# A change to a kernel

A Trainium2 kernel in raw Bass. Each change is traced through the code before it is run; then its result is given, and at the end why.

## The inputs

The reference program's inputs, by name, type and shape:

~~~text
x: float32 [12500, 256]
src: int32 [200000]
dst: int32 [200000]
L0_gnn_W: float32 [256, 256]
L0_gnn_att_src: float32 [4, 64]
L0_gnn_att_dst: float32 [4, 64]
L0_gnn_bias: float32 [256]
L0_gnn_ln_gamma: float32 [256]
L0_gnn_ln_beta: float32 [256]
L0_mix_w_norm1: float32 [256]
L0_mix_w_qkv: float32 [256, 768]
L0_mix_w_out: float32 [256, 256]
L0_mix_b_out: float32 [256]
L0_mix_w_norm2: float32 [256]
L0_ffn_gamma: float32 [256]
L0_ffn_beta: float32 [256]
L0_ffn_Wr: float32 [256, 8]
L0_ffn_br: float32 [8]
L0_ffn_W1: float32 [8, 256, 512]
L0_ffn_b1: float32 [8, 512]
L0_ffn_W2: float32 [8, 512, 256]
L0_ffn_b2: float32 [8, 256]
~~~

## The kernel

This version passes the check below. Parts that the changes do not touch are left out, as marked.

~~~python
import math
from contextlib import ExitStack, contextmanager
import concourse.bass as bass
from concourse import mybir
P = 128
N = 12500
D = 256
E = 200000
TILES = (N + P - 1) // P
TAIL = N - (TILES - 1) * P
NP = TILES * P
GH = 4
# ... lines 13 to 16 left out
SUM = D + GH
ROW = D + 2 * GH
WIDE = D + 4 * GH
G = 4
SPAN = G * P
SUPERS = -(-E // SPAN)
RING = 6
TURN = RING * G
TURNS = -(-SUPERS // RING)
COLS = TURNS * TURN
WINDOWS = TILES
PAIRS = SUPERS + WINDOWS - 1
PAIR_RING = 8
PAIR_HEAD = PAIR_RING
MSGS = 4
# ... lines 32 to 37 stand in the diff
assert all(x * INVERSE >> INVERSE_BITS == x // RING for x in range(SUPERS))
assert PAIRS % PAIR_RING == 0 and PAIRS <= 512 and SUPERS <= 512
EPART = 125
ECOL = E // EPART
NO_NODE = (1 << 15) - 1
CHUNK = 7
CHUNKS = TILES // CHUNK
X_RING = 4
R_RING = 4
assert CHUNKS * CHUNK == TILES and CHUNKS % 2 == 0
SPREAD = 50.0
FAR = 1e30
EXPERTS = 8
HID = 512
HC = HID // P
# ... lines 53 to 58 left out
ROW_RING = 3
# ... lines 60 to 70 left out
RMAX = bass.bass_isa.ReduceOp.max
class Store:
    pass
def allocate(nc, ctx):
    def sb(name, shape, dt=F32):
        return ctx.enter_context(nc.sbuf_tensor(name, shape, dt))
# ... lines 77 to 86 left out
    s.turned = nc.dram_tensor("turned", [CHUNKS * P, CHUNK * D], F32).ap()
# ... lines 88 to 100 left out
    s.ident = sb("ident", [P, P])
# ... lines 102 to 109 left out
    before = nc.snapshot_sems()
# ... lines 111 to 128 left out
def from_item(eng, sem, n, first, value):
    if not isinstance(n, int) or n >= first:
        eng.wait_ge(sem, value)
def fixed(eng, value):
    return value if isinstance(value, int) else eng.snap(value)
# ... lines 134 to 148 left out
def project(nc, s, x, src_table, dst_row, dst, W, att_src, att_dst, gat_bias, w_norm1, w_qkv):
    with ExitStack() as ctx:
        def sb(name, shape, dt=F32):
            return ctx.enter_context(nc.sbuf_tensor(name, shape, dt))
        def psum(name, shape):
            return ctx.enter_context(nc.psum_tensor(name, shape, F32))
        def sem(name):
            return nc.alloc_semaphore(name=name)
# ... lines 157 to 215 left out
        with nc.Block() as block:
            @block.sync
            def _(sp):
                def load(c):
                    full = min((c + 1) * CHUNK, TILES - 1) - c * CHUNK
                    if c >= X_RING:
                        sp.wait_ge(r_ready, (c - X_RING + 1) * CHUNK)
                        sp.wait_ge(stats_done, (c - X_RING + 1) * CHUNK)
                    sp.dma_start(x_in[:, c % X_RING, 0:full, :],
                                 x[c * CHUNK * P:(c * CHUNK + full) * P, :].rearrange("(t p) d -> p t d", p=P)).then_inc(x_loaded[c % X_RING], 16)
                def store(c):
                    sp.wait_ge(rT_ready, (c + 1) * CHUNK)
                    sp.dma_start(s.turned[c * P:(c + 1) * P, :], rT[:, c % 2, :, :].rearrange("p t d -> p (t d)")).then_inc(turned_stored[c % 2], 16)
# ... lines 229 to 232 left out
                load(0)
# ... lines 234 to 237 left out
                for c in range(1, X_RING):
                    load(c)
# ... lines 240 to 249 left out
                for c in range(CHUNKS):
                    if c + X_RING < CHUNKS:
                        load(c + X_RING)
# ... lines 253 to 257 left out
            def _(g):
                g.memset(s.ident[:, :], 0.0).then_inc(ident_set, 1)
                g.wait_ge(ident_set, 1)
                g.affine_select(out=s.ident[:, :], in_=s.ident[:, :], compare_op=ALU.not_equal, fill=1.0,
# ... lines 262 to 280 left out
                while step:
# ... lines 282 to 286 left out
                    g.indirect_dma_start(found[:, :], None, dst_rows,
                                         bass.IndirectOffsetOnAxis(ap=probe[:, :], axis=0)).then_inc(probed, 16)
# ... lines 289 to 403 left out
            def _(act):
# ... lines 405 to 410 left out
                def copy_rT(t):
# ... lines 412 to 416 left out
                    act.activation(rT[:, c % 2, t % CHUNK, :], ps_t[:, t % 2, 0:D], ACT.Copy).then_inc(rT_ready, 1)
                def columns(t):
                    act.wait_ge(h_ready, t + 1)
                    act.activation(s.sums[:, t, D:ROW], ps_h[:, t % 2, D:ROW], ACT.Copy, scale=h_scale[:, t:t + 1]).then_inc(cols_ready, 1)
                    act.activation(s.scores[:, t, :].rearrange("p (a h) -> p a h", a=2),
                                   ps_h[:, t % 2, D:WIDE].rearrange("p (a b) -> p a b", a=2)[:, :, 0:GH],
                                   ACT.Copy, scale=h_scale[:, t:t + 1]).then_inc(cols_ready, 1)
# ... lines 424 to 443 left out
            def _(pe):
                pe.wait_ge(ident_set, 2)
                def transpose_r(t):
# ... lines 447 to 449 left out
                    for c in range(C):
                        mm = pe.transpose(ps_t[:, t % 2, c * P:(c + 1) * P], r[:, t % R_RING, c * P:(c + 1) * P], s.ident[:, :])
                    mm.then_inc(rT_psum, 1)
                def project_h(t):
# ... lines 454 to 459 left out
                    for c in range(C):
                        mm = pe.matmul(ps_h[:, t % 2, 0:WIDE], rT[:, t // CHUNK % 2, t % CHUNK, c * P:(c + 1) * P], w_ext[:, c, :],
                                       start=(c == 0), stop=(c == C - 1))
                    mm.then_inc(h_psum, 1)
                in_turn([transpose_r, project_h], [0, 2], TILES)
def check_inputs(nc, s, plan):
    with ExitStack() as ctx:
        def sb(name, shape, dt=F32):
            return ctx.enter_context(nc.sbuf_tensor(name, shape, dt))
# ... lines 469 to 494 left out
def faulty(eng, s, k):
    return eng.value_load(s.fault[0:1, k:k + 1], min_val=0, max_val=1)
def sort_by_window(nc, s, dst_table):
    with ExitStack() as ctx:
        def sb(name, shape, dt=F32):
            return ctx.enter_context(nc.sbuf_tensor(name, shape, dt))
        def sem(name):
            return nc.alloc_semaphore(name=name)
# ... lines 503 to 505 left out
        window = sb("j_window", [P, COLS])
        before = sb("j_before", [P, P])
        hot = sb("j_hot", [P, P])
# ... lines 509 to 522 left out
        ps_rank = ctx.enter_context(nc.psum_tensor("j_ps_rank", [P, 512], F32))
        ps_count = ctx.enter_context(nc.psum_tensor("j_ps_count", [P, 512], F32))
# ... lines 525 to 527 left out
        hot_ready = sem("j_hot_ready")
# ... lines 529 to 533 left out
        with nc.Block() as block:
# ... lines 535 to 540 left out
            def _(g):
                with g.If(faulty(g, s, 0) != 0):
# ... lines 543 to 546 left out
                    with g.Fori(0, COLS // 2) as i:
                        for u in range(2):
                            g.wait_ge(placed, i * 2 + (u + 1))
                            g.sem_inc(s.wait_seen, 1)
                            g.indirect_dma_start(s.src_placed, bass.IndirectOffsetOnAxis(ap=entry_i[:, :], axis=0),
                                                 src_now[:, :], None).then_inc(scattered[u], 16)
                            g.indirect_dma_start(s.dst_placed, bass.IndirectOffsetOnAxis(ap=pos_i[:, :], axis=0),
# ... lines 554 to 560 left out
            def _(pe):
                with pe.If(faulty(pe, s, 0) != 0):
                    with pe.Fori(0, COLS) as c:
                        pe.wait_ge(hot_ready, c + 1)
                        pe.matmul(ps_count[:, 0:P], s.ones[:, :], hot[:, :], start=True, stop=True).then_inc(counted, 1)
                    pe.wait_ge(masked, 2)
                    with pe.Fori(0, COLS) as c:
                        pe.wait_ge(hot_ready, c + (COLS + 1))
                        pe.matmul(ps_count[:, 0:P], s.ones[:, :], hot[:, :], start=True, stop=True)
                        pe.matmul(ps_rank[:, 0:P], before[:, :], hot[:, :], start=True, stop=True).then_inc(counted, 1)
            @block.vector
            def _(v):
                with v.If(faulty(v, s, 0) != 0):
# ... lines 574 to 578 left out
                    v.tensor_scalar(window[:, :], window_i[:, :], float(P - 1), None, ALU.min).then_inc(step, 1)
                    v.wait_ge(step, 4)
                    def one_hot(c):
                        v.tensor_scalar(hot[:, :], s.row_iota[:, :], window[:, bass.ds(c, 1)], None, ALU.is_equal).then_inc(hot_ready, 1)
# ... lines 583 to 591 left out
                    v.tensor_tensor(own[:, :], start[:, 1:P + 1], s.ident[:, :], ALU.mult).then_inc(step, 1)
# ... lines 593 to 597 left out
                    def place_chunk(c, u, turn, n):
                        one_hot(c)
                        from_item(v, scattered[1 - u], c, 1, turn * 32 + 32 * u)
                        v.tensor_copy(src_now[:, :], every_src[:, bass.ds(c, 1)]).then_inc(placed_parts, 1)
                        v.tensor_copy(dst_now[:, :], every_dst[:, bass.ds(c, 1)]).then_inc(placed_parts, 1)
# ... lines 603 to 605 left out
                        v.tensor_tensor(own[:, :], place[:, :], hot[:, :], ALU.mult).then_inc(step, 1)
# ... lines 607 to 627 left out
def plan_pairs(nc, s, plan):
    with ExitStack() as ctx:
        def sb(name, shape, dt=F32):
            return ctx.enter_context(nc.sbuf_tensor(name, shape, dt))
        def sem(name):
            return nc.alloc_semaphore(name=name)
# ... lines 634 to 637 left out
        after = sb("after", [P, PAIRS])
# ... lines 639 to 642 left out
        ps_window = ctx.enter_context(nc.psum_tensor("plan_ps_window", [P, 512], F32))
        ps_crossed = ctx.enter_context(nc.psum_tensor("plan_ps_crossed", [P, 512], F32))
# ... lines 645 to 651 left out
        with nc.Block() as block:
            @block.sync
            def _(sp):
# ... lines 655 to 661 left out
                sp.dma_start(plan.entry[:, :], s.entry_dram.rearrange("(p c) -> p c", c=PAIR_RING * ENTRY)).then_inc(packed, 16)
                sp.dma_start(plan.window[:, :], s.window_dram.rearrange("(p c) -> p c", c=PAIR_RING)).then_inc(packed, 16)
                sp.dma_start(plan.pairs_before[:, :], s.before_dram.rearrange("(p c) -> p c", c=PAIR_RING)).then_inc(packed, 16)
                sp.wait_ge(packed, 48)
            @block.gpsimd
            def _(g):
                g.wait_ge(plan.index_in[0], 16)
                for q in range(EARLY):
                    for k in range(G):
                        g.indirect_dma_start(plan.rows[:, q, k, :], None, s.node_rows,
                                             bass.IndirectOffsetOnAxis(ap=plan.index[:, 0, q * G + k:q * G + k + 1], axis=0)).then_inc(plan.rows_in[q], 16)
            @block.tensor
            def _(pe):
                pe.wait_ge(masks, 2)
                pe.matmul(ps_window[:, 0:PAIRS], s.ones[0:WINDOWS, :], after[0:WINDOWS, :], start=True, stop=True)
                pe.matmul(ps_crossed[:, 0:SUPERS + 1], s.ones[0:WINDOWS, :], crossed[0:WINDOWS, :], start=True, stop=True).then_inc(counted, 1)
# ... lines 678 to 710 left out
def shift_by_target(nc, s, plan):
    with ExitStack() as ctx:
        def sb(name, shape, dt=F32):
            return ctx.enter_context(nc.sbuf_tensor(name, shape, dt))
        def sem(name):
            return nc.alloc_semaphore(name=name)
        index = sb("l_index", [P, G], I32)
        targets = sb("l_targets", [P, SPAN], I16)
        rows = sb("l_rows", [P, G, ROW])
        away = sb("l_away", [P, G, P])
        wide = sb("l_wide", [P, G, GH, P])
        reach = sb("l_reach", [P, G, GH, P])
        best = sb("l_best", [P, GH, G])
        best_of = sb("l_best_of", [P, GH])
        peaks = sb("l_peaks", [P, TILES, GH])
        ps_wide = ctx.enter_context(nc.psum_tensor("l_ps_wide", [P, G, 512], F32))
# ... lines 727 to 730 left out
        turned = sem("l_turned")
        folded = sem("l_folded")
        STEPS = 3 + 2 * G
        with nc.Block() as block:
            @block.sync
            def _(sp):
                with sp.If(faulty(sp, s, 1) != 0):
                    table = s.src_table.rearrange("(p c) o -> p (c o)", p=P)
                    with sp.Fori(0, PAIRS) as n:
                        past = sp.value_load(plan.entry_row[0:1, bass.ds(n, 1), 2], min_val=1, max_val=SUPERS)
                        sp.wait_ge(folded, n + 1)
                        sp.dma_start(index[:, :], table[:, bass.ds(past * G - G, G)]).then_inc(edges_in, 16)
                        sp.dma_start(targets[:, :], s.dst_row[bass.ds(past * SPAN - SPAN, SPAN), :].rearrange("n o -> (n o)").partition_broadcast(P))\
                          .then_inc(edges_in, 16)
            @block.gpsimd
            def _(g):
                with g.If(faulty(g, s, 1) != 0):
                    with g.Fori(0, PAIRS) as n:
                        g.wait_ge(edges_in, n * 32 + 32)
                        g.sem_inc(s.wait_seen, 1)
                        for k in range(G):
                            g.indirect_dma_start(rows[:, k, :], None, s.node_rows,
                                                 bass.IndirectOffsetOnAxis(ap=index[:, k:k + 1], axis=0)).then_inc(rows_in, 16)
            @block.tensor
            def _(pe):
                with pe.If(faulty(pe, s, 1) != 0):
                    with pe.Fori(0, PAIRS) as n:
                        pe.wait_ge(wide_ready, n + 1)
                        for k in range(G):
                            for h in range(GH):
                                mm = pe.matmul(ps_wide[:, k, h * P:(h + 1) * P], wide[:, k, h, :], s.ident[:, :], start=True, stop=True)
                        mm.then_inc(turned, 1)
            @block.vector
            def _(v):
                with v.If(faulty(v, s, 1) != 0):
                    v.tensor_copy(peaks[:, :, :], s.scores[:, :, 0:GH]).then_inc(folded, 1)
                    with v.Fori(0, PAIRS) as n:
                        w = v.value_load(plan.window_row[0:1, bass.ds(n, 1)], min_val=0, max_val=WINDOWS - 1)
# ... lines 769 to 771 left out
                        v.tensor_scalar(away[:, :, :], targets[:, :].rearrange("p (g n) -> p g n", g=G), plan.node_id[:, bass.ds(n, 1)], -1.0,
                                        ALU.is_equal, ALU.add).then_inc(step, 1)
                        v.wait_ge(rows_in, n * (16 * G) + 16 * G)
                        v.tensor_copy(wide[:, :, :, :],
                                      rows[:, :, D:D + GH].unsqueeze(3).to_broadcast([P, G, GH, P])).then_inc(wide_ready, 1)
                        v.wait_ge(step, m + 1)
                        v.tensor_scalar(away[:, :, :], away[:, :, :], FAR, None, ALU.mult).then_inc(step, 1)
                        v.wait_ge(turned, n + 1)
                        v.wait_ge(step, m + 2)
                        for k in range(G):
                            v.tensor_tensor(reach[:, k, :, :], ps_wide[:, k, :].rearrange("p (h n) -> p h n", h=GH),
                                            away[:, k, :].unsqueeze(1).to_broadcast([P, GH, P]), ALU.add).then_inc(step, 1)
                        v.wait_ge(step, m + (2 + G))
                        for k in range(G):
                            v.tensor_reduce(best[:, :, k:k + 1], reach[:, k, :, :], AX.X, ALU.max).then_inc(step, 1)
                        v.wait_ge(step, m + (2 + 2 * G))
                        v.tensor_reduce(best_of[:, :], best[:, :, :], AX.X, ALU.max).then_inc(step, 1)
                        v.wait_ge(step, m + (3 + 2 * G))
                        mine = peaks[:, bass.ds(w, 1), :].rearrange("p t h -> p (t h)")
# ... lines 791 to 806 left out
    return at
KV_AT = {KV_FIRST + 7 * t // 3: t for t in range(TILES)}
MIX_AT = paced()
assert len(MIX_AT) == TILES
assert len(MIX_AT) == TILES
def attend_edges(nc, s, plan, x, w_out, b_out, out):
    with ExitStack() as ctx:
        def sb(name, shape, dt=F32):
            return ctx.enter_context(nc.sbuf_tensor(name, shape, dt))
        def sem(name):
# ... lines 817 to 823 stand in the diff
        hot = sb("hot", [P, MSGS, SPAN])
        e1 = sb("e1", [P, 2, G, 2 * GH])
        e2 = sb("e2", [P, 2, G, 2 * GH])
        e3 = sb("e3", [P, 2, G, GH])
        e4 = sb("e4", [P, 2, G, GH])
        msg = sb("msg", [P, MSGS, G, SUM])
        blank = sb("c_blank", [P, 1, XW])
        area = sb("area", [P, 10 * D])
        values = sb("values", [P, 2, C, P + 1])
        wo = sb("wo", [P, C, D])
        bout = sb("bout", [1, D])
        bout_parts = sb("bout_parts", [1, PARTS, D], BF16)
        ones_h = sb("ones_h", [1, P], BF16)
        z = sb("z", [P, 2, MH])
        rT = area[:, 0:2 * D].rearrange("p (u n) -> p u n", u=2)
        exps = area[:, 2 * D:4 * D]
        keys = area[:, 4 * D:6 * D].rearrange("p (u n) -> p u n", u=2)
        q_out = area[:, 6 * D:8 * D].rearrange("p (u n) -> p u n", u=2)
        q_in = area[:, 0:2 * D].rearrange("p (u n) -> p u n", u=2)
        x_row = area[:, 2 * D:4 * D].rearrange("p (u n) -> p u n", u=2)
        xn = area[:, 4 * D:6 * D].rearrange("p (u n) -> p u n", u=2)
        hh = area[:, 6 * D:8 * D].rearrange("p (u n) -> p u n", u=2)
        heads = area[:, 8 * D:9 * D]
# ... lines 847 to 854 stand in the diff
        ps_q = ctx.enter_context(nc.psum_tensor("ps_q", [P, 512], F32))
        ps_acc = ctx.enter_context(nc.psum_tensor("ps_acc", [P, 512], F32))
        acc = ps_acc[:, 0:C * (P + 1)].rearrange("p (c n) -> p c n", c=C)
        att = ps_acc[:, 0:C * (P + 4)].rearrange("p (c n) -> p c n", c=C)
        ps_turn = ps_q[:, 0:D]
        ps_out = ps_kv[:, 0:D]
        blank_set = sem("c_blank_set")
        blank_stored = sem("c_blank_stored")
        index_in = plan.index_in
        targets_in = [sem(f"c_targets_in{j}") for j in range(RING)]
        rows_in = plan.rows_in
        arrived = sem("c_arrived")
        slot_free = sem("c_slot_free")
# ... lines 868 to 876 stand in the diff
        e_bounded = sem("c_e_bounded")
        w_ready = sem("c_w_ready")
        den_ready = sem("c_den_ready")
        msg_ready = sem("c_msg_ready")
        sum_psum = sem("c_sum_psum")
        sum_added = sem("c_sum_added")
        self_step = sem("c_self_step")
        self_exp = sem("c_self_exp")
        self_set = sem("c_self_set")
# ... lines 886 to 915 left out
        def in_pairs(steps, lag, at=()):
            for n in range(PAIRS + max(lag)):
                for k, step in enumerate(steps):
                    if 0 <= n - lag[k] < PAIRS:
                        step(n - lag[k], (n - lag[k]) % PAIR_RING)
                for table, late, step in at:
                    if n - late in table:
                        step(table[n - late])
        with nc.Block() as block:
            @block.sync
            def _(sp):
                table = s.src_table.rearrange("(p c) o -> p (c o)", p=P)
                def fetch_targets(q):
                    j = q % RING
                    sp.dma_start(targets[:, j, :], s.dst_row[q * SPAN:(q + 1) * SPAN, :].rearrange("n o -> (n o)").partition_broadcast(P))\
# ... lines 931 to 933 left out
                def track(q):
                    j = q % RING
                    turn = q // RING
                    sp.wait_ge(rows_in[j], turn * (16 * G) + 16 * G)
# ... lines 938 to 942 left out
                    weighed = sp.value_load(plan.pairs_before[before // PAIR_RING:before // PAIR_RING + 1, before % PAIR_RING:before % PAIR_RING + 1],
                                            min_val=1, max_val=PAIRS)
# ... lines 945 to 958 left out
            def _(g):
# ... lines 960 to 963 left out
                def gather(q, m, two_turns):
# ... lines 965 to 972 left out
                    for k in range(G):
                        g.indirect_dma_start(rows[:, j, k, :], None, s.node_rows,
                                             bass.IndirectOffsetOnAxis(ap=index[:, b, j * G + k:j * G + k + 1], axis=0)).then_inc(rows_in[j], 16)
                for m in range(EARLY, UNROLL):
                    gather(m, m, 0)
                with g.Fori(1, LOOPS) as i:
                    for m in range(UNROLL):
                        gather(i * UNROLL + m, m, i)
                for q in range(LOOPS * UNROLL, SUPERS):
# ... lines 982 to 988 stand in the diff
                v.wait_ge(table_step, 2)
# ... lines 990 to 996 stand in the diff
                v.wait_ge(self_step, 1)
                v.scalar_tensor_tensor(self_t[:, :, :], self_w[:, :, :], 0.2, self_w[:, :, :], ALU.mult, ALU.max).then_inc(self_step, 1)
                v.wait_ge(self_step, 2)
                v.tensor_tensor(self_w[:, :, :], self_t[:, :, :], s.shift[:, :, GH:2 * GH], ALU.subtract).then_inc(self_step, 1)
                v.wait_ge(self_step, 3)
                v.tensor_scalar(self_t[:, :, :], self_w[:, :, :], 0.0, None, ALU.min).then_inc(self_step, 1)
                v.memset(values[:, :, :, :], 1.0).then_inc(ones_set, 1)
                v.wait_ge(self_exp, 1)
                v.tensor_copy(s.sums[:, :, D:SUM], self_w[:, :, :]).then_inc(self_set, 1)
                windows = [v.alloc_register(f"window{k}") for k in range(PAIR_RING)]
                slots = [v.alloc_register(f"slot{k}") for k in range(4)]
                arrivals = [v.alloc_register(f"arrival{k}") for k in range(2)]
                unused = v.alloc_register("unused")
                needed = v.alloc_register("needed")
                def slot(j):
                    return v.snap(slots[j % 4], min_val=0, max_val=RING - 1)
                def look_up(n, j):
                    v.load([slots[j % 4], windows[j], arrivals[j % 2], unused],
                           plan.entry[n // PAIR_RING:n // PAIR_RING + 1, 4 * j:4 * j + 4])
                def one_hot(n, j):
# ... lines 1017 to 1029 stand in the diff
                    v.wait_ge(tgt_folded, n + 1)
                    v.tensor_tensor(e2[:, j % 2, :, :], rows[:, bass.ds(here, 1), :, D:ROW].rearrange("p j g k -> p (j g) k"),
                                    e1[:, j % 2, :, :], ALU.add).then_inc(scored, 1)
                def leaky(n, j):
                    v.wait_ge(scored, n + 1)
                    v.tensor_tensor(e3[:, j % 2, :, :], e2[:, j % 2, :, 0:GH], e2[:, j % 2, :, GH:2 * GH], ALU.max).then_inc(e_ready, 1)
                def weigh(n, j):
                    here = slot(j)
                    v.wait_ge(w_ready, n + 1)
                    m = msg[:, j % MSGS, :, :]
                    v.tensor_tensor(m[:, :, 0:D].rearrange("p g (h f) -> p g h f", h=GH),
                                    rows[:, bass.ds(here, 1), :, 0:D].rearrange("p j g (h f) -> p (j g) h f", h=GH),
                                    ps_w[:, 0:G * GH].rearrange("p (g h) -> p g h", g=G).unsqueeze(3).to_broadcast([P, G, GH, GF]), ALU.mult).then_inc(msg_ready, 1)
# ... lines 1043 to 1046 left out
                def add_sum(n, j):
                    w = v.snap(windows[j], min_val=0, max_val=WINDOWS - 1)
                    v.wait_ge(self_set, 1 + min(n + 1, TILES))
                    v.wait_ge(sum_psum, n + 1)
                    from_item(v, sum_added, n, 1, n)
                    dest = s.sums[:, bass.ds(w, 1), 0:SUM].rearrange("p t d -> p (t d)")
# ... lines 1053 to 1061 left out
                def keep_kv(t):
# ... lines 1063 to 1068 left out
                    for q in range(PARTS):
                        v.tensor_copy(bout_parts[:, q, :], bout[:, :]).then_inc(bias_split, 1)
                        if q + 1 < PARTS:
# ... lines 1072 to 1094 left out
                    v.wait_ge(out_psum, t + 1)
                    if t >= 2:
                        v.wait_ge(mixed_stored[u], 16 * (t // 2))
                    v.tensor_tensor(hh[:, u, :], ps_out, xn[:, u, :], ALU.add).then_inc(hh_ready, 1)
                def measure(t):
                    v.wait_ge(hh_ready, t + 1)
                    v.bn_stats(s.mix_stats[:, t, :], hh[:, t % 2, :]).then_inc(s.mix_stat, 1)
                in_pairs([own_row, one_hot, fold, add_sum, score, leaky, weigh, look_up], [0, 1, 2, 6, 2, 2, 3, 0],
                         [(KV_AT, 3, elu), (KV_AT, 6, keep_kv), (MIX_AT, 2, divide), (MIX_AT, 5, add_xn), (MIX_AT, 5, measure)])
# ... lines 1104 to 1112 stand in the diff
                def weights(n, j):
                    act.wait_ge(e_bounded, n + 1)
                    from_item(act, sum_psum, n, MSGS, n - (MSGS - 1))
                    act.activation(msg[:, j % MSGS, :, D:SUM], e4[:, j % 2, :, :], ACT.Exp, scale=-1.0).then_inc(den_ready, 1)
                    from_item(act, msg_ready, n, 1, n)
                    act.activation(ps_w[:, 0:G * GH].rearrange("p (g h) -> p g h", g=G), e4[:, j % 2, :, :], ACT.Exp, scale=-1.0).then_inc(w_ready, 1)
                def load_rT(t):
                    c, i = t // CHUNK, t % CHUNK
                    if t >= 2:
                        act.wait_ge(kv_psum, t - 1)
                    act.dma_start(rT[:, t % 2, :], s.turned[c * P:(c + 1) * P, i * D:(i + 1) * D]).then_inc(rT_in[t % 2], 16)
                def exponents(t):
# ... lines 1125 to 1133 left out
                    act.activation(values[:, u, :, 0:P], ps_kv[:, D:2 * D].rearrange("p (c n) -> p c n", c=C), ACT.Copy).then_inc(v_ready, 1)
                    if t == TILES - 1:
                        act.activation(values[:, u, :, P:P + 1], s.valid[:, t:t + 1].unsqueeze(2).to_broadcast([P, C, 1]), ACT.Copy).then_inc(v_ready, 1)
# ... lines 1137 to 1162 left out
                    act.dma_start(s.residual[t * P:(t + 1) * P, :], xn[:, t % 2, :]).then_inc(xn_stored[t % 2], 16)
                def copy_headsT(t):
                    act.wait_ge(headsT_psum, t + 1)
                    if t >= 1:
                        act.wait_ge(out_psum, t)
                    act.activation(headsT, ps_turn, ACT.Copy).then_inc(headsT_ready, 1)
                def store_hh(t):
                    act.wait_ge(hh_ready, t + 1)
                    act.dma_start(s.mixed[t * P:(t + 1) * P, :], hh[:, t % 2, :]).then_inc(mixed_stored[t % 2], 16)
# ... lines 1172 to 1178 stand in the diff
                          (MIX_AT, -3, load_mix), (MIX_AT, 0, normalise), (MIX_AT, 2, store_xn), (MIX_AT, 3, copy_headsT),
                          (MIX_AT, 6, store_hh)])
                act.wait_ge(blank_stored, 16)
                for u in range(2):
                    act.wait_ge(xn_stored[u], 16 * (TILES // 2))
# ... lines 1184 to 1207 stand in the diff
                    pe.wait_ge(hot_ready, n + 1)
                    from_item(pe, sum_added, n, 2, n - 1)
                    for k in range(G):
                        mm = pe.matmul(ps_sum[:, j % 2, 0:SUM], hot[:, j % MSGS, k * P:(k + 1) * P], msg[:, j % MSGS, k, :],
                                       start=(k == 0), stop=(k == G - 1))
                    mm.then_inc(sum_psum, 1)
                def kv_and_q(t):
                    u = t % 2
                    pe.wait_ge(rT_in[u], 16 * (t // 2 + 1))
# ... lines 1217 to 1222 left out
                    for m in range(C):
                        for c in range(C):
                            mm = pe.matmul(ps_q[:, m * P:(m + 1) * P], s.wq[:, c, m * P:(m + 1) * P], rT[:, u, c * P:(c + 1) * P],
                                           start=(c == 0), stop=(c == C - 1))
                    mm.then_inc(kv_psum, 1)
                def accumulate(t):
# ... lines 1229 to 1231 left out
                    for m in range(C):
                        mm = pe.matmul(acc[:, m, :], keys[:, u, m * P:(m + 1) * P], values[:, u, m, :],
                                       start=False, stop=(t == TILES - 1), skip_group_check=True)
                    mm.then_inc(acc_done, 1)
                def attend(t):
# ... lines 1237 to 1240 left out
                    for c in range(C):
                        mm = pe.matmul(ps_acc[:, c * (P + 4):(c + 1) * (P + 4)], q_in[:, u, c * P:(c + 1) * P], s.kv[:, c, :],
                                       start=True, stop=True)
                    mm.then_inc(attended, 1)
                def turn_heads(t):
# ... lines 1246 to 1248 left out
                    for c in range(C):
                        mm = pe.transpose(ps_turn[:, c * P:(c + 1) * P], heads[:, c * P:(c + 1) * P], s.ident[:, :])
                    mm.then_inc(headsT_psum, 1)
                def project_out(t):
                    u = t % 2
                    if t == 0:
                        pe.wait_ge(weights_in, 32)
                        pe.wait_ge(bias_split, 1 + PARTS)
                    if t >= 1:
                        pe.wait_ge(hh_ready, t)
                    for q in range(PARTS):
                        pe.matmul(ps_out, ones_h[:, :], bout_parts[:, q, :], start=(q == 0), stop=False)
                    pe.wait_ge(headsT_ready, t + 1)
                    for c in range(C):
                        mm = pe.matmul(ps_out, headsT[:, c * P:(c + 1) * P], wo[:, c, :], start=False, stop=(c == C - 1))
                    mm.then_inc(out_psum, 1)
# ... lines 1265 to 1271 stand in the diff
    with ExitStack() as ctx:
        def sb(name, shape, dt=F32):
            return ctx.enter_context(nc.sbuf_tensor(name, shape, dt))
        def psum(name, shape):
            return ctx.enter_context(nc.psum_tensor(name, shape, F32))
        def sem(name):
            return nc.alloc_semaphore(name=name)
        GE = [P, CHUNK, EXPERTS]
        xn = sb("f_xn", [P, 2, CHUNK, D])
# ... lines 1281 to 1329 left out
        earlier = sb("f_earlier", [P, P])
# ... lines 1331 to 1390 left out
        with nc.Block() as block:
            @block.sync
            def _(sp):
                def load(c):
                    u = c % 2
                    full = min((c + 1) * CHUNK, TILES - 1) - c * CHUNK
                    if c >= 2:
                        sp.wait_ge(summed, c - 1)
                        sp.wait_ge(joined, c - 1)
                    for table, into in ((s.residual, xn), (s.mixed, hh)):
                        sp.dma_start(into[:, u, :, :], table[c * CHUNK * P:(c + 1) * CHUNK * P, :].rearrange("(t p) d -> p t d", p=P))\
                          .then_inc(loaded[u], 16)
                    sp.dma_start(x_row[:, u, 0:full, :], x[c * CHUNK * P:(c * CHUNK + full) * P, :].rearrange("(t p) d -> p t d", p=P))\
                      .then_inc(loaded[u], 16)
                    if c == CHUNKS - 1:
                        sp.dma_start(x_row[0:TAIL, u, CHUNK - 1, :], x[N - TAIL:N, :]).then_inc(last_loaded, 16)
# ... lines 1407 to 1411 left out
                load(0)
# ... lines 1413 to 1421 left out
                load(1)
                sp.wait_ge(blank_set, 2)
                sp.dma_start(s.expert_in[EXPERTS * CAP:EXPERTS * CAP + P, :], blank[:, :]).then_inc(blank_stored, 16)
                for c in range(CHUNKS):
                    store(c)
                    if c + 2 < CHUNKS:
                        load(c + 2)
# ... lines 1429 to 1437 left out
                for e in range(EXPERTS):
                    row = sp.value_load(end_row[0:1, e:e + 1], min_val=0, max_val=EXPERTS * CAP - P)
                    sp.dma_start(s.expert_in[bass.ds(row, P), :], blank[:, :]).then_inc(tails_stored, 16)
# ... lines 1441 to 1444 left out
            def _(g):
# ... lines 1446 to 1461 left out
                for c in range(CHUNKS):
# ... lines 1463 to 1472 left out
                    for i in range(CHUNK):
                        count = TAIL if c * CHUNK + i == TILES - 1 else P
                        for k in range(2):
                            g.indirect_dma_start(s.expert_in, bass.IndirectOffsetOnAxis(ap=slot[0:count, j, k, i:i + 1], axis=0),
# ... lines 1477 to 1480 left out
            def _(act):
# ... lines 1482 to 1504 left out
                def make_rows(c):
# ... lines 1506 to 1510 left out
                    for i in range(CHUNK + 1):
# ... lines 1512 to 1515 left out
                        if i >= 1:
                            act.wait_ge(rowsT_psum, t)
                            act.activation(rowsT[:, (t - 1) % 2, :, :], ps_t[:, (t - 1) % 2, 0:D].rearrange("p (c n) -> p c n", c=C), ACT.Copy).then_inc(rowsT_ready, 1)
# ... lines 1519 to 1522 left out
            def _(pe):
# ... lines 1524 to 1530 left out
                def turn_rows(c):
                    if c >= 2:
                        pe.wait_ge(logit_read, c - 1)
                    for i in range(CHUNK + 1):
                        t = c * CHUNK + i
                        if i < CHUNK:
# ... lines 1537 to 1539 left out
                            for k in range(C):
                                mm = pe.transpose(ps_t[:, t % 2, k * P:(k + 1) * P], rows[:, c % ROW_RING, i, k * P:(k + 1) * P], s.ident[:, :])
                            mm.then_inc(rowsT_psum, 1)
                        if i >= 1:
                            pe.wait_ge(rowsT_ready, t)
                            for k in range(C):
                                mm = pe.matmul(ps_l[:, c % 2, (i - 1) * EXPERTS:i * EXPERTS], rowsT[:, (t - 1) % 2, k, :], wr[:, k, :],
                                               start=(k == 0), stop=(k == C - 1))
                    mm.then_inc(logit_psum, 1)
                pe.wait_ge(router_set, C)
                for c in range(C):
                    mm = pe.matmul(ps_fold[:, 0:EXPERTS], beta_wide[:, c, :], wr[:, c, :], start=(c == 0), stop=(c == C - 1))
                mm.then_inc(router_psum, 1)
                pe.wait_ge(consts, 8)
                pe.wait_ge(router_set, 2 * C)
                def fold_bias(c):
# ... lines 1556 to 1560 left out
                    for e in range(k * EXPERTS // 2, (k + 1) * EXPERTS // 2):
                        for h in range(HC):
                            for m in range(C):
                                mm = pe.matmul(ps_fold[:, e * HC + h:e * HC + h + 1], s.w1[:, e, m * HID + h * P:m * HID + (h + 1) * P], beta_col[:, m:m + 1],
                                               start=(m == 0), stop=(m == C - 1))
                    mm.then_inc(fold_psum, 1)
# ... lines 1567 to 1792 left out
def flat(table, t, *cols):
    part = table[(slice(None), bass.ds(t, 1)) + cols]
    return part.rearrange("p t d -> p (t d)") if len(part.shape) == 3 else part
def run_experts(nc, s, b2, out):
    with ExitStack() as ctx:
        def sb(name, shape, dt=F32):
            return ctx.enter_context(nc.sbuf_tensor(name, shape, dt))
        def psum(name):
            return ctx.enter_context(nc.psum_tensor(name, [P, 2, 512], F32))
        def sem(name):
            return nc.alloc_semaphore(name=name)
# ... lines 1804 to 1832 left out
        def expert_registers(eng, name):
            experts = [eng.alloc_register(f"{name}_expert{k}") for k in range(EX_RING)]
            def look_up(n, j, turn):
                if j % 4 == 0:
                    eng.load(experts[j:j + 4], s.expert_of[0:1, bass.ds(n, 4)])
            def expert(j):
                return eng.snap(experts[j], min_val=0, max_val=EXPERTS - 1)
            return look_up, expert
        with nc.Block() as block:
            @block.sync
            def _(sp):
                sp.dma_start(b2_b.rearrange("p e d -> p (e d)"), b2.rearrange("e d -> (e d)").partition_broadcast(P)).then_inc(b2_in, 16)
                sp.sem_inc(adds_done, 1)
                def load(n, j, turn):
                    row = sp.value_load(s.tile_row[0:1, bass.ds(n, 1)], min_val=0, max_val=EXPERTS * CAP)
                    if not isinstance(n, int) or n >= EX_RING:
                        sp.wait_ge(added[j], turn * 16)
                        sp.sem_inc(adds_done, 1)
                    sp.dma_start(rows[:, j, :], s.expert_in[bass.ds(row, P), :]).then_inc(loaded[j], 16)
                in_tiles(sp, [load], [0])
# ... lines 1853 to 1856 left out
            def _(g):
                def add_rows(n, j, turn):
                    before = g.value_load(s.adds_before[0:1, bass.ds(n, 1)], min_val=1, max_val=EX_TILES)
# ... lines 1860 to 1862 left out
                    g.indirect_dma_start(out, bass.IndirectOffsetOnAxis(ap=rows[:, j, D:D + 1].bitcast(I32), axis=0),
# ... lines 1864 to 1868 left out
            def _(pe):
                look_up, expert = expert_registers(pe, "pe")
                pe.wait_ge(s.experts_in, EXPERT_LOADS)
                def turn_rows(n, j, turn):
                    pe.wait_ge(loaded[j], turn * 16 + 16)
                    from_item(pe, rowsT_ready, n, 2, n - 1)
                    for c in range(C):
                        mm = pe.transpose(ps_t[:, j % 2, c * P:(c + 1) * P], rows[:, j, c * P:(c + 1) * P], s.ident[:, :])
                    mm.then_inc(rowsT_psum, 1)
                def up(n, j, turn):
                    pe.wait_ge(w1_ready, n + 1)
                    pe.wait_ge(rowsT_ready, n + 1)
                    from_item(pe, act_ready, n, 2, n - 1)
                    for k in range(HC):
                        for c in range(C):
                            a = c * HID + k * P
                            mm = pe.matmul(ps_hT[:, j % 2, k * P:(k + 1) * P], w1_now[:, j % 2, a:a + P], rowsT[:, j % 2, c, :],
                                           start=(c == 0), stop=(c == C - 1))
                    mm.then_inc(hT_psum, 1)
                def down(n, j, turn):
                    e = expert(j)
                    pe.wait_ge(act_ready, n + 1)
                    from_item(pe, out_ready, n, 2, n - 1)
                    for c in range(HC):
                        mm = pe.matmul(ps_out[:, j % 2, 0:D], actT[:, j % 2, c, :],
                                       s.w2[:, bass.ds(e, 1), c * D:(c + 1) * D].rearrange("p e n -> p (e n)"),
                                       start=(c == 0), stop=(c == HC - 1))
                    mm.then_inc(out_psum, 1)
                in_tiles(pe, [look_up, turn_rows, down, up], [0, 0, 3, 1])
            @block.scalar
            def _(act):
                look_up, expert = expert_registers(act, "act")
                act.wait_ge(s.experts_in, EXPERT_LOADS)
                def gelu(n, j, turn):
                    e = expert(j)
                    act.wait_ge(hT_psum, n + 1)
                    for c in range(HC):
                        ins = act.activation(actT[:, j % 2, c, :], ps_hT[:, j % 2, c * P:(c + 1) * P], ACT.Gelu,
                                             bias=s.b1T[:, bass.ds(e * HC + c, 1)])
# ... lines 1908 to 1910 left out
            def _(v):
# ... lines 1912 to 1917 left out
                def place_w1(n, j, turn):
                    e = expert(j)
                    from_item(v, hT_psum, n, 2, n - 1)
                    v.tensor_copy(w1_now[:, j % 2, :], s.w1[:, bass.ds(e, 1), :].rearrange("p e n -> p (e n)")).then_inc(w1_ready, 1)
                def gate(n, j, turn):
                    v.wait_ge(loaded[j], turn * 16 + 16)
                    v.tensor_scalar(part[:, j:j + 1], rows[:, j, D + 1:D + 2], s.expert_f[:, bass.ds(n, 1)], rows[:, j, D + 2:D + 3],
# ... lines 1925 to 1942 left out
def program(nc, x, src_table, dst_row, dst_table, dst, W, att_src, att_dst, gat_bias, ln_gamma, ln_beta, w_norm1, w_qkv, w_out, b_out, w_norm2,
            gamma, beta, Wr, br, W1, b1, W2, b2, out):
    with ExitStack() as ctx:
        def sb(name, shape, dt=F32):
            return ctx.enter_context(nc.sbuf_tensor(name, shape, dt))
        s = allocate(nc, ctx)
        s.fault = sb("fault", [P, 2], I32)
        s.mix_stats = sb("mix_stats", [P, TILES, 6])
        s.mix_stat = ctx.enter_context(nc.semaphore("mix_stat"))
        s.wait_seen = ctx.enter_context(nc.semaphore("wait_seen"))
        with stage(nc):
            project(nc, s, x, src_table, dst_row, dst, W, att_src, att_dst, gat_bias, w_norm1, w_qkv)
        with stage(nc), ExitStack() as plan_ctx:
            plan = Plan()
            plan.node_id = plan_ctx.enter_context(nc.sbuf_tensor("pair_node_id", [P, PAIRS], F32))
            plan.entry = plan_ctx.enter_context(nc.sbuf_tensor("pair_entry", [PAIRS // PAIR_RING, PAIR_RING * ENTRY], I32))
            plan.window = plan_ctx.enter_context(nc.sbuf_tensor("pair_window", [PAIRS // PAIR_RING, PAIR_RING], I32))
            plan.pairs_before = plan_ctx.enter_context(nc.sbuf_tensor("pairs_before", [(SUPERS + 1) // PAIR_RING, PAIR_RING], I32))
            plan.rows = plan_ctx.enter_context(nc.sbuf_tensor("rows", [P, RING, G, ROW], F32))
            plan.index = plan_ctx.enter_context(nc.sbuf_tensor("index", [P, 2, TURN], I32))
            plan.rows_in = [nc.alloc_semaphore(name=f"c_rows_in{j}") for j in range(RING)]
            plan.index_in = [nc.alloc_semaphore(name=f"c_index_in{b}") for b in range(2)]
            with ExitStack() as row_ctx:
                plan.count = row_ctx.enter_context(nc.sbuf_tensor("count", [P, 512], F32))
                plan.counts_set = nc.alloc_semaphore(name="b_counts_set")
                plan.entry_row = row_ctx.enter_context(nc.sbuf_tensor("entry_row", [1, PAIRS, ENTRY], I32))
                plan.window_row = row_ctx.enter_context(nc.sbuf_tensor("window_row", [1, PAIRS], I32))
                plan.pairs_before_row = row_ctx.enter_context(nc.sbuf_tensor("pairs_before_row", [1, SUPERS + 1], I32))
# ... lines 1971 to 2013 left out
~~~

## The check

Each version is built for the chip and then run in the instruction-level simulator with its race detector on. The run must end, and the outputs must be finite and agree with the reference within bounds. A version can fail by a data race, a semaphore race, a deadlock, NaN or inf, wrong values, a read of memory that it has not written, or a refusal by the build. The simulator fills memory that was never written with NaN and refuses most reads of bytes that still belong to an earlier tile.

## Change 1, to the kernel above

~~~diff
--- before.py
+++ after.py
@@ -32,6 +32,7 @@
 EARLY = 3
 ENTRY = 4
 PARTS = 3
+WIDE_REACH = PARTS * 2 * GH
 INVERSE_BITS = 10
 INVERSE = -(-(1 << INVERSE_BITS) // RING)
 SPAN_BITS = SPAN.bit_length() - 1
@@ -817,7 +818,7 @@
             return nc.alloc_semaphore(name=name)
         targets = sb("targets", [P, RING, SPAN], I16)
         rows, index = plan.rows, plan.index
-        ident_h = sb("ident_h", [P, P], BF16)
+        turn_and_reach = sb("turn_and_reach", [P, 2, P + WIDE_REACH], BF16)
         reach_parts = sb("reach_parts", [P, TILES, PARTS, 2 * GH], BF16)
         self_w = sb("self_w", [P, TILES, GH])
         hotT = sb("hotT", [P, 2, SPAN], BF16)
@@ -847,8 +848,7 @@
         headsT = area[:, 9 * D:10 * D]
         reach = area[:, 0:TILES * 2 * GH].rearrange("p (t k) -> p t k", t=TILES)
         self_t = area[:, 4 * D:4 * D + TILES * GH].rearrange("p (t k) -> p t k", t=TILES)
-        ps_hot = ctx.enter_context(nc.psum_tensor("ps_hot", [P, 1024], BF16))
-        ps_tgt = ctx.enter_context(nc.psum_tensor("ps_tgt", [P, 512], F32))
+        ps_edge = ctx.enter_context(nc.psum_tensor("ps_edge", [P, G, 256], F32))
         ps_w = ctx.enter_context(nc.psum_tensor("ps_w", [P, 512], F32))
         ps_sum = ctx.enter_context(nc.psum_tensor("ps_sum", [P, 2, 512], F32))
         ps_kv = ctx.enter_context(nc.psum_tensor("ps_kv", [P, 512], F32))
@@ -868,9 +868,9 @@
         table_step = sem("c_table_step")
         table_ready = sem("c_table_ready")
         hotT_ready = sem("c_hotT_ready")
-        turned = sem("c_turned")
+        reach_set = sem("c_reach_set")
         hot_ready = sem("c_hot_ready")
-        tgt_psum = sem("c_tgt_psum")
+        edge_psum = sem("c_edge_psum")
         tgt_folded = sem("c_tgt_folded")
         scored = sem("c_scored")
         e_ready = sem("c_e_ready")
@@ -982,7 +982,8 @@
                     gather(q, q % UNROLL, q // UNROLL)
             @block.vector
             def _(v):
-                v.tensor_copy(ident_h[:, :], s.ident[:, :]).then_inc(table_ready, 1)
+                for u in range(2):
+                    v.tensor_copy(turn_and_reach[:, u, 0:P], s.ident[:, :]).then_inc(table_ready, 1)
                 v.tensor_tensor(reach[:, :, 0:GH], s.shift[:, :, 0:GH], s.shift[:, :, GH:2 * GH], ALU.subtract).then_inc(table_step, 1)
                 v.scalar_tensor_tensor(reach[:, :, GH:2 * GH], s.shift[:, :, 0:GH], 0.2, s.shift[:, :, GH:2 * GH],
                                        ALU.mult, ALU.subtract).then_inc(table_step, 1)
@@ -990,7 +991,7 @@
                 for q in range(PARTS):
                     v.tensor_copy(reach_parts[:, :, q, :], reach[:, :, :]).then_inc(table_ready, 1)
                     if q + 1 < PARTS:
-                        v.wait_ge(table_ready, q + 2)
+                        v.wait_ge(table_ready, q + 3)
                         v.tensor_tensor(reach[:, :, :], reach[:, :, :], reach_parts[:, :, q, :], ALU.subtract).then_inc(table_step, 1)
                         v.wait_ge(table_step, q + 3)
                 v.tensor_tensor(self_w[:, :, :], s.scores[:, :, 0:GH], s.scores[:, :, GH:2 * GH], ALU.add).then_inc(self_step, 1)
@@ -1017,13 +1018,16 @@
                     here = slot(j)
                     v.reg_alu(needed, arrivals[j % 2], 1, ALU.max)
                     v.wait_ge(arrived, v.snap(needed, min_val=1, max_val=SUPERS))
-                    from_item(v, tgt_psum, n, 2, n - 1)
+                    from_item(v, edge_psum, n, 2, n - 1)
+                    w = v.snap(windows[j], min_val=0, max_val=WINDOWS - 1)
+                    v.tensor_copy(turn_and_reach[:, j % 2, P:P + WIDE_REACH],
+                                  reach_parts[:, bass.ds(w, 1), :, :].rearrange("p t q k -> p (t q k)")).then_inc(reach_set, 1)
                     v.tensor_scalar(hotT[:, j % 2, :], targets[:, bass.ds(here, 1), :].rearrange("p j n -> p (j n)"),
                                     plan.node_id[:, n:n + 1], None, ALU.is_equal).then_inc(hotT_ready, 1)
                 def fold(n, j):
-                    v.wait_ge(tgt_psum, n + 1)
+                    v.wait_ge(edge_psum, n + 1)
                     v.tensor_reduce(e1[:, j % 2, :, :],
-                                    ps_tgt[:, 0:G * PARTS * 2 * GH].rearrange("p (g q k) -> p g k q", g=G, q=PARTS),
+                                    ps_edge[:, :, P:P + WIDE_REACH].rearrange("p g (q k) -> p g k q", q=PARTS),
                                     AX.X, ALU.add).then_inc(tgt_folded, 1)
                 def score(n, j):
                     here = slot(j)
@@ -1104,9 +1108,9 @@
             @block.scalar
             def _(act):
                 def copy_hot(n, j):
-                    act.wait_ge(turned, n + 1)
+                    act.wait_ge(tgt_folded, n + 1)
                     from_item(act, sum_psum, n, MSGS, n - (MSGS - 1))
-                    act.activation(hot[:, j % MSGS, :], ps_hot[:, 0:SPAN], ACT.Copy).then_inc(hot_ready, 1)
+                    act.activation(hot[:, j % MSGS, :].rearrange("p (g n) -> p g n", g=G), ps_edge[:, :, 0:P], ACT.Copy).then_inc(hot_ready, 1)
                 def bound(n, j):
                     act.wait_ge(e_ready, n + 1)
                     act.activation(e4[:, j % 2, :, :], e3[:, j % 2, :, :], ACT.Relu, scale=-1.0).then_inc(e_bounded, 1)
@@ -1172,7 +1176,7 @@
                 act.wait_ge(self_step, 4)
                 act.activation(self_w[:, :, :], self_t[:, :, :], ACT.Exp).then_inc(self_exp, 1)
                 act.wait_ge(blank_set, 2)
-                act.wait_ge(table_ready, 1 + PARTS)
+                act.wait_ge(table_ready, 2 + PARTS)
                 act.dma_start(out[N:N + P, :], blank[:, 0, 0:D]).then_inc(blank_stored, 16)
                 in_pairs([bound, copy_hot, weights], [1, 0, 1],
                          [(KV_AT, -3, load_rT), (KV_AT, 0, exponents), (KV_AT, 3, store_q),
@@ -1184,24 +1188,15 @@
                     act.wait_ge(mixed_stored[u], 16 * (TILES // 2))
             @block.tensor
             def _(pe):
-                pe.wait_ge(table_ready, 1 + PARTS)
-                windows = [pe.alloc_register(f"pe_window{k}") for k in range(4)]
-                def turn_hot(n, j):
+                pe.wait_ge(table_ready, 2 + PARTS)
+                def turn_and_look_up(n, j):
                     pe.wait_ge(hotT_ready, n + 1)
+                    pe.wait_ge(reach_set, n + 1)
                     from_item(pe, hot_ready, n, 1, n)
                     for k in range(G):
-                        mm = pe.transpose(ps_hot[:, k * P:(k + 1) * P], hotT[:, j % 2, k * P:(k + 1) * P], ident_h[:, :])
-                    mm.then_inc(turned, 1)
-                def target_scores(n, j):
-                    if j % 4 == 0:
-                        pe.load(windows, plan.window[n // PAIR_RING:n // PAIR_RING + 1, j:j + 4])
-                    w = pe.snap(windows[j % 4], min_val=0, max_val=WINDOWS - 1)
-                    from_item(pe, tgt_folded, n, 1, n)
-                    wide = PARTS * 2 * GH
-                    for k in range(G):
-                        mm = pe.matmul(ps_tgt[:, k * wide:(k + 1) * wide], hotT[:, j % 2, k * P:(k + 1) * P],
-                                       reach_parts[:, bass.ds(w, 1), :, :].rearrange("p t q k -> p (t q k)"), start=True, stop=True)
-                    mm.then_inc(tgt_psum, 1)
+                        mm = pe.matmul(ps_edge[:, k, 0:P + WIDE_REACH], hotT[:, j % 2, k * P:(k + 1) * P], turn_and_reach[:, j % 2, :],
+                                       start=True, stop=True)
+                    mm.then_inc(edge_psum, 1)
                 def sum_pair(n, j):
                     pe.wait_ge(msg_ready, n + 1)
                     pe.wait_ge(den_ready, n + 1)
@@ -1265,7 +1260,7 @@
                 pe.wait_ge(blank_set, 2)
                 pe.matmul(ps_acc[:, 0:D], s.ident[:, :], blank[:, 0, 0:D], start=True, stop=False, skip_group_check=True)
                 pe.matmul(ps_acc[:, D:C * (P + 1)], s.ident[:, :], blank[:, 0, D + 1:D + 1 + C], start=False, stop=False, skip_group_check=True)
-                in_pairs([turn_hot, target_scores, sum_pair], [0, 0, 3],
+                in_pairs([turn_and_look_up, sum_pair], [0, 3],
                          [(KV_AT, 3, accumulate), (KV_AT, 0, kv_and_q),
                           (MIX_AT, 4, project_out), (MIX_AT, 2, turn_heads), (MIX_AT, 0, attend)])
 def finish(nc, s, x, ln_gamma, ln_beta, w_norm2, gamma, beta, Wr, br, W1, b1, W2, out):
~~~

### Trace

1. Diff inventory, in order.
- `WIDE_REACH = PARTS * 2 * GH` = 24.
- `ident_h` (256 bytes per partition) becomes `turn_and_reach` [P, 2, 152] BF16 (608 bytes).
- `ps_hot` and `ps_tgt` become `ps_edge` [P, 4, 256] F32.
- Semaphores `turned`, `tgt_psum` are replaced by `reach_set`, `edge_psum`.
- Vector setup: two identity copies, and the wait becomes `q + 3`.
- `one_hot` also copies a window's `reach_parts`; `fold` reads `ps_edge[:, :, P:...]`.
- `copy_hot` waits on `tgt_folded` and reads `ps_edge[:, :, 0:P]`.
- ACT and PE wait for `table_ready` 2 + PARTS = 5.
- PE: one matmul per k replaces a transpose and a matmul; its step list becomes `[0, 3]`.

2. PSUM space. Before: hot 1, tgt 1, w 1, sum 2, kv 1, q 1, acc 1 = 8 banks. `ps_edge` is 4 × 1024 = 4096 bytes, 2 banks, so the sum remains 8. SBUF grows by 352 bytes; the full total is not printed.

3. Matmul legality. Output k starts at byte 1024k and is 608 bytes long: k=0 and k=1 sit in bank 0, k=2 and k=3 in bank 1, none crossing. The stationary operand is `hotT` [128, 128] BF16, the moving one [128, 152] BF16, the output F32. Could `start=True` for k=1 spoil k=0 in the same bank? The Trainium skill's PSUM page says the flag clears bits, not data, and each product here is a complete group, so nothing accumulates afterwards.

4. Values. Columns 0:128 are hotT.T @ identity, the exact 0/1 one-hot with edges on partitions. Columns 128:152 are hotT.T @ reach parts in order (q k). `fold` views [P, 4, (3 8)] as p g k q and reduces q to [P, 4, 8], the shape of `e1[:, j % 2]`. `copy_hot` copies [P, 4, 128] into [P, 4, 128]. Both Vector and Scalar may read PSUM, and both destinations are in SBUF.

5. `table_ready` counts. Identity copies give 1, 2; part copies give 3, 4, 5. The q=0 wait is 3 and the q=1 wait is 4, each its own copy. The ACT and PE waits at 5 cover everything. ACT's `load_rT` overwrites `area`, where `reach` lives, only after that 5.

6. New read on Vector: `one_hot` reads `reach_parts`, whose q=2 copy (increment 5) has no Vector wait of its own. Is it a same-engine read of unfinished bytes? After that copy come the `self_w` add, `v.wait_ge(self_step, 1)`, then waits on 2, 3 and `self_exp`. The add was issued behind the q=2 copy on an engine that the skill describes as strict FIFO, and whose next op starts after the pipe drains unless the ops are unheld. `self_step` 1 is therefore the completion of a later Vector instruction. Several further Vector instructions intervene as well, and the Vector page says one intervening op removes the stale read. The bytes are settled; whether a detector credits a later instruction's completion is the residual doubt. The passing code depends on that kind of credit for PE, where only the last `mm` increments.

7. Window register. `look_up(n)` runs last in iteration n and loads `windows[n % 8]`; `one_hot(n)` runs in iteration n+1. For n=0 the load is iteration 0, the use iteration 1. For n=8 the load is iteration 8, where `add_sum(2)` is active; `windows[0]` was last used by `add_sum(0)` in iteration 6. The value is the one `add_sum` uses for its destination window, so it names the same window as the pair.

8. Buffer reuse of `turn_and_reach` and `hotT`. `one_hot(n)` waits `edge_psum` >= n-1 for n >= 2: n=2 waits 1, meaning pair 0 is consumed. n=487 waits 486, meaning pair 485. The new copy sits after that wait. PE waits both `hotT_ready` and `reach_set` at n+1. The identity columns are never rewritten.

9. `ps_edge` reuse and collisions. PE(n) waits `hot_ready` >= n, so `copy_hot(n-1)` is done, and that one waited `tgt_folded` >= n. Thus fold(n-1) precedes copy(n-1), which precedes PE(n). Vector and Scalar never read a bank together, and PE never writes under either. The removed PE wait on `tgt_folded` is carried by this chain.

10. Deadlock question: `copy_hot(n)` now needs fold(n), in Vector iteration n+2, while it used to need only `one_hot(n)` in iteration n+1. What ACT work does Vector need before that fold?
- `weigh(n-2)` in iteration n+1 needs `weights(n-2)`, ACT iteration n-1: earlier.
- `add_sum(n-5)` needs `sum_pair(n-5)`, PE iteration n-2, and `one_hot(n+1)` needs PE edge n-1.
- fold(n) needs PE edge n, which needs `copy_hot(n-1)` and `one_hot(n)`: both earlier.
- `sum_pair(n-3)` needs `weigh(n-3)` (iteration n) and `add_sum(n-5)` (iteration n+1).
Start: `copy_hot(0)` waits for fold(0) in Vector iteration 2; neither `weigh` nor `add_sum` has begun. End: `copy_hot(487)` waits for fold(487) in Vector iteration 489, which Vector runs since its maximum lag is 6.

11. Side work in Vector iteration n+1. `elu` at index n-2 needs ACT `exponents` of iteration n-2. `add_xn` at index n-4 needs `project_out` in PE iteration n, which needs `copy_headsT` in ACT iteration n-1. It also waits `mixed_stored` for tile t-2, issued by ACT at that tile's index + 6. This must be at most n-1, so tiles two apart need a distance of at least 3 pairs. `paced()` is left out. KV takes about 228 of 488 pairs, leaving roughly 2.5 pairs per mix tile, or about 5 for two tiles. A spacing of 1 twice would hang, and nothing printed indicates it.

12. PE's own order is not made stricter: the old `target_scores(n)` already waited `tgt_folded` >= n. Mix and KV steps on PE see the same Vector progress as before.

13. Weighing. The banks fit, shapes and counts agree, and both ring reuses are guarded. The riskiest new access is Vector's read of `reach_parts` part 2, closed by `v.wait_ge(self_step, 1)` behind a later Vector instruction. Next is the later `copy_hot` against tightly paced mix tiles. A pass is expected.

Verdict before the run: it passes the check (chance of passing: 83 in 100).

### Result

The version passed the check. It also gave the right result on a Trainium2 chip.

## Why change 1 passed

A near version failed with a data race:

~~~text
PsumBankConflict: PSUM bank conflict (core 0): Activation READ(ps_edge) and the earlier DVE READ(ps_edge) both use PSUM bank 0, partitions 0-31, and nothing orders them: the earlier instruction is DVE instruction #473 and engine Activation is only synchronized with DVE instructions through #469.
Prior Instruction I-10176 : DVE TensorReduce wait:S[c_edge_psum]>=1 out=[dt.float32@e1_set:[[64, 128], [1, 32]]] in=[dt.float32@ps_edge_set+128:[[1024, 128], [256, 4], [1, 8], [8, 3]]] op=AluOpType.add axis=AxisListType.X  update:S[c_tgt_folded]++1
[cut]
~~~

From that version to this one:

~~~diff
--- before.py
+++ after.py
@@ -1109,5 +1109,5 @@
             def _(act):
                 def copy_hot(n, j):
-                    act.wait_ge(edge_psum, n + 1)
+                    act.wait_ge(tgt_folded, n + 1)
                     from_item(act, sum_psum, n, MSGS, n - (MSGS - 1))
                     act.activation(hot[:, j % MSGS, :].rearrange("p (g n) -> p g n", g=G), ps_edge[:, :, 0:P], ACT.Copy).then_inc(hot_ready, 1)
@@ -1194,5 +1194,4 @@
                     pe.wait_ge(reach_set, n + 1)
                     from_item(pe, hot_ready, n, 1, n)
-                    from_item(pe, tgt_folded, n, 1, n)
                     for k in range(G):
                         mm = pe.matmul(ps_edge[:, k, 0:P + WIDE_REACH], hotT[:, j % 2, k * P:(k + 1) * P], turn_and_reach[:, j % 2, :],
~~~

The most fragile place is `ps_edge`. Each matmul writes both the turned one-hot (columns 0 to 127) and the target scores (columns 128 to 151), so Vector's `fold` and Scalar's `copy_hot` read the same two banks. Disjoint columns do not help. The rule comes from the Trainium skill's PSUM page, and the message enforces it: two engines may not access one bank and quadrant at once, even when both only read.

In the near version `copy_hot` waited on `edge_psum`, the same event that releases `fold`. The message names the pair: the Activation read of `ps_edge` against the `TensorReduce` I-10176, which waits for `c_edge_psum>=1`. Scalar was synchronized only through DVE #469, while the reduce is #473.

Here `act.wait_ge(tgt_folded, n + 1)` puts `copy_hot(n)` behind `fold(n)`. In the other direction, `from_item(pe, hot_ready, n, 1, n)` holds matmul n until `copy_hot(n-1)` is done, and `fold(n)` waits for matmul n. The order is matmul, fold, copy, next matmul. This chain also carries the near version's removed PE wait on `tgt_folded`.

The later copy closes no printed cycle: Vector's steps ahead of `fold(n)` need `weights` and `exponents` only from earlier Scalar iterations.

The trace in hindsight. The forecast was right. Step 9 decided it: the chain from `tgt_folded` through `hot_ready` to the next matmul keeps the readers apart and PE off both. The pass settles for the checker step 6's doubt over the `reach_parts` copy, which rests on a later Vector instruction's completion. It also settles step 11's doubt: the spacing from `paced()`, a left-out function, was only estimated there, and no hang occurred. Step 2 could not total SBUF from the printed lines; the build accepted it.

To carry over. When a change merges two PSUM tensors so that Vector and Scalar read different columns of the same bank, check that one reader waits for the other's completion and not merely for the matmul. Then check that the next matmul waits for the last reader, and that the added wait closes no cycle.
